# A change to a kernel

A Trainium2 kernel in raw Bass. Each change is traced through the code before it is run; then its result is given, and at the end why.

## The inputs

From the reference program:

~~~python
kernel_name = 'mk_xattn_ffn_d4_seqx_r8_1cff67'
~~~

The reference program's inputs, by name, type and shape:

~~~text
x: float32 [2, 256, 512]
ctx_4096: float32 [2, 512, 512]
mask_BxSxS2_ff0: float32 [2, 256, 512]
mask_SxS2_bk0: bool [256, 512]
L0_xattn_wq: float32 [512, 4096]
L0_xattn_wk: float32 [512, 1024]
L0_xattn_wv: float32 [512, 1024]
L0_xattn_wo: float32 [4096, 512]
L0_ffn_w12: float32 [1024, 512]
L0_ffn_b12: float32 [1024]
L0_ffn_w3: float32 [512, 512]
L0_ffn_b3: float32 [512]
L1_xattn_Wq: float32 [1536, 512]
L1_xattn_Wk: float32 [384, 512]
L1_xattn_Wv: float32 [384, 512]
L1_xattn_Wo: float32 [512, 1536]
L1_ffn_W_base: float32 [512, 512]
L1_ffn_b_base: float32 [512]
L1_ffn_W_router: float32 [8, 512]
L1_ffn_b_router: float32 [8]
L1_ffn_lora_A: float32 [8, 512, 16]
L1_ffn_lora_B: float32 [8, 16, 512]
L2_xattn_Wq: float32 [512, 4096]
L2_xattn_Wk: float32 [512, 512]
L2_xattn_Wv: float32 [512, 512]
L2_xattn_Wo: float32 [4096, 512]
L2_ffn_A: float32 [64, 16, 512]
L2_ffn_B: float32 [64, 512, 16]
L2_ffn_Wr: float32 [64, 512]
L3_xattn_w_q: float32 [512, 512]
L3_xattn_w_k: float32 [128, 512]
L3_xattn_w_v: float32 [128, 512]
L3_xattn_w_out: float32 [512, 512]
L3_ffn_W1: float32 [2048, 512]
L3_ffn_b1: float32 [2048]
L3_ffn_W2: float32 [512, 2048]
L3_ffn_b2: float32 [512]
~~~

## The kernel

This version passes the check below. Parts that the changes do not touch are left out, as marked.

~~~python
from contextlib import ExitStack
import numpy as np
import concourse.bass as bass
from concourse import mybir
ALU = mybir.AluOpType
ACT = mybir.ActivationFunctionType
AX = mybir.AxisListType
F32 = mybir.dt.float32
F32R = mybir.dt.float32r
BF16 = mybir.dt.bfloat16
F16 = mybir.dt.float16
U8 = mybir.dt.uint8
P = 128
B, SQ, SK, D = 2, 256, 512, 512
T = B * SQ
C = B * SK
DK = D // P
TT = T // P
HG = 4
# ... lines 20 to 22 left out
FFN_H = 2048
# ... lines 24 to 30 left out
        self.scale = float(hd) ** -0.5
        self.packed = hd == 96
        self.ahead = self_keys
        self.qt = 3 if self.packed else HG
# ... lines 35 to 38 left out
TILES = 2 * B * HG
UNITS = B * HG
P_SCALE, V_SCALE = 2.0 ** 15, 2.0 ** 14
V_LEAST = 1e-30
PIPE = TILES + 4
def program(nc, A, out):
    ctx = ExitStack()
    with ctx:
# ... lines 47 to 49 left out
        def at(name, shape, dt, kb):
            return nc.alloc_sbuf_tensor_at(name, shape, dt, offset=base + int(kb * KB))
        def sem(name):
            return ctx.enter_context(nc.semaphore(name))
# ... lines 54 to 57 left out
        W = {"q": [at("wq_hi", [P, 4, 512], F32R, 64), at("wq_lo", [P, 4, 512], F32R, 72)],
# ... lines 59 to 63 left out
        ident = at("ident", [P, P], F32, 116)
# ... lines 65 to 70 left out
        nmax = at("nmax", [P, TILES], F32, 116.8125)
        rsum = at("rsum", [P, TILES], F32, 116.875)
        rinv = at("rinv", [P, TILES], F32, 116.9375)
        R0 = 117.5
# ... lines 75 to 79 left out
        def attention_space(l):
# ... lines 81 to 88 left out
            s.q = [[take(f"q{i}_{n}", [P, HG, T], F32R) for n in ("hi", "lo")] for i in range(2)]
            s.k = [take("k_hi", [P, B, l.keys], F32R), take("k_lo", [P, B, l.keys], F32R)]
            s.v = take("v", [P, B, 2 * l.kt, l.hd], F16)
            s.pt = take("pt", [P, 3, 2, 2 * l.kt, P], F16)
            s.ab = take("ab", [P, 3, 2, l.keys], F16)
            s.vs = take("vs", [P, B, l.keys], F32)
            s.vab = take("vab", [P, B, 2, l.keys], F16)
            if l.rope:
                s.cos, s.sin = take("cos", [P, SK], F32), take("sin", [P, SK], F32)
                s.ra, s.rb = take("ra", [P, 2, 512], F32), take("rb", [P, 2, 512], F32)
                s.mask = take("mask", [P, TT, SK], F32)
# ... lines 100 to 111 stand in the diff
        l3o = at("l3_o", [P, 2, SQ], F32, R0 + 86)
        l3r = at("l3_r", [P, 2, SQ], F32, R0 + 88)
        vmax = at("v_max", [P, B, 2], F32, 117.03125)
        vlim = at("v_limit", [P, B], F32, 117.0625)
        vdiv = at("v_divisor", [P, B], F32, 117.09375)
        vrec = at("v_inverse", [P, 2, B], F32, 117.125)
        vout = at("v_out_scale", [P, 2, B], F32, 117.15625)
# ... lines 119 to 150 left out
        HT = FFN_H // P
        q_w2 = at("q_w2", [P, HT, D], BF16, 32)
        q_w1 = [at(f"q_w1_{i}", [P, 2, FFN_H], BF16, kb) for i, kb in enumerate((48, 96))]
# ... lines 154 to 158 left out
        q_b1 = at("q_b1", [P, HT], F32, 61.25)
# ... lines 160 to 174 left out
        w1_ints = nc.dram_tensor("first_weight_rounded", (P, DK, FFN_H), BF16, kind="Internal").ap()
        w2_ints = nc.dram_tensor("second_weight_rounded", (P, HT, D), BF16, kind="Internal").ap()
# ... lines 177 to 187 left out
        ps_s = ctx.enter_context(nc.psum_tensor("ps_s", [P, 4, 512], F32))
        ps_t = [ctx.enter_context(nc.psum_tensor(f"ps_t{i}", [P, 512], F32)) for i in range(3)]
        ps_o = ctx.enter_context(nc.psum_tensor("ps_o", [P, 512], F32))
        turn_banks = [ps_t[0], ps_t[1], ps_t[2], ps_o]
        ring = [ps_s[:, i, :] for i in range(4)]
# ... lines 193 to 195 left out
        s_lay = sem("layer_consts_in")
# ... lines 197 to 208 left out
        w_in = {r: sem(f"w_{r}_in") for r in ("q", "kv", "o", "f")}
        w_rdy = {r: sem(f"w_{r}_split") for r in ("q", "kv", "o", "f")}
# ... lines 211 to 244 left out
        s_wout = [sem("even_rounded_rows_stored"), sem("odd_rounded_rows_stored")]
        s_wback = [sem("first_weight_rounded_in"), sem("second_weight_rounded_in")]
        s_out = sem("stored")
# ... lines 248 to 252 left out
        START = {}
# ... lines 254 to 286 left out
        def load(sp, role, n, src, before, parts=P, cols=512, tiles=4):
            if before is not None:
                sp.wait_ge(w_rdy[before[0]], before[1] * 8)
            sp.dma_start(RAW[role][0:parts, 0:tiles, 0:cols], src).then_inc(w_in[role], 16)
# ... lines 291 to 301 left out
        def split(pool, role, n, used, piece, parts=P, cols=512, flat=False):
# ... lines 303 to 306 left out
            w, hi, lo = (a[:, :, :].rearrange("p a n -> p (a n)")[:, piece * cols:(piece + 1) * cols] if flat else
# ... lines 308 to 429 left out
        def hi_act(e, dst, src, g, scale=1.0):
            e.wait_ge(g_full, g + 1)
            e.activation(dst, src, ACT.Copy, scale=scale).then_inc(g_hi, 1)
        def lo_dve(e, dst, hi, src, hin, scale=1.0):
# ... lines 434 to 573 left out
        row_maxima, row_rounding = RowMaxima(), RowRounding()
        class Attention:
# ... lines 576 to 592 left out
                def job(name, g, slots):
                    kind, i = name[0].lower(), int(name[1])
                    j = Job(len(self.jobs), kind, g, i, name[0].isupper(), slots[-1])
                    self.jobs.append(j)
                    for part, k in enumerate(slots):
                        self.parts.setdefault(k, []).append((j, part))
                    self.ended.setdefault(j.end, []).append(j)
# ... lines 600 to 852 left out
            def bank(self, j):
                return (ring[3] if self.l.rope else ps_t[0][:, :], ps_t[2][:, :])[j.n % 2]
# ... lines 855 to 993 left out
                def attend(u):
                    b = u // HG % B
                    if u % HG == 0 and u // UNITS % l.kv_every == 0:
                        e.wait_ge(s_vT[b], 16 * (c.sets + u // UNITS // l.kv_every + 1))
                    for t in (2 * u, 2 * u + 1):
                        n = c.tile + t
                        e.wait_ge(s_pT[n % 3], 16 * (n // 3 + 1))
                    if u >= 1:
                        e.wait_ge(s_olo, c.unit + u)
                    o = ps_o[0:hd, 0:SQ].rearrange("p (t q) -> p t q", t=2)
                    for kk in range(l.kt):
                        mm = passes(e, o, [sp.v[:, b, part + kk, :] for part in (0, l.kt)],
                                    [sp.pt[:, u % 3, :, part + kk, :] for part in (0, l.kt)], kk == 0, kk == l.kt - 1)
                    mm.then_inc(s_pv, 1)
# ... lines 1008 to 1018 left out
            def act(self, e):
                l, c, sp = self.l, self.c, self.s
                hd = l.hd
                for k in self.slots:
# ... lines 1023 to 1044 left out
                    for kv, b in self.sets.get(k, ()):
# ... lines 1046 to 1048 left out
                        e.activation(sp.vab[0:hd, b, 0, :], sp.vs[0:hd, b, :], ACT.Copy,
                                     scale=vrec[0:hd, kv % 2, b:b + 1]).then_inc(s_va, 1)
                    if 0 <= k < self.N:
                        i = k % TILES
                        e.wait_ge(s_max, c.tile + k + 1)
                        e.activation(self.scores_out(k), self.scores_out(k), ACT.Exp, bias=nmax[:, i:i + 1],
                                     scale=-1.0 if l.rope else 1.0, accum_out=rsum[:, i:i + 1]).then_inc(s_exp, 1)
                    if self.rounding:
                        self.rounding.act_spread(e, k, self.row_piece_at, self.row_bank)
                    for j in self.ended.get(k - 2, ()):
                        if j.rope is not None:
                            e.wait_ge(s_ra, j.rope + 1)
                            e.activation(self.qk_tile(j, 0), sp.ra[:, j.rope % 2, :], ACT.Copy,
                                         scale=l.scale if j.kind == "q" else 1.0).then_inc(g_hi, 1)
                    u = self.unit_at(k)
                    if u is not None:
                        kv, b = u // UNITS // l.kv_every, u // HG % B
                        e.wait_ge(s_pv, c.unit + u + 1)
                        e.activation(self.o_planes(u, hd)[0], ps_o[0:hd, 0:SQ], ACT.Copy,
                                     scale=vout[0:hd, kv % 2, b:b + 1]).then_inc(s_ohi, 1)
            def dve(self, e, link):
                l, c, sp = self.l, self.c, self.s
                hd = l.hd
                def largest(k):
                    g, i = k // TILES, k % TILES
                    b, qt = i // (2 * HG), i % 2
# ... lines 1075 to 1081 left out
                def values_scale(j):
                    e.wait_ge(s_kept, c.kept + j.kept + 1)
                    e.tensor_reduce(vmax[0:hd, j.i, int(j.own):int(j.own) + 1], self.kept(j), AX.X, ALU.max,
                                    apply_absolute_value=True).then_inc(g_free, 1)
# ... lines 1086 to 1184 left out
        s_f0e, s_f0s, s_f0hi, s_f0lo = (sem(f"f0_{n}") for n in ("exp", "bias_negated", "hi", "lo"))
# ... lines 1186 to 1195 left out
        def f0_pool(e):
            e.wait_ge(w_in["o"], c0.o * 16 + 16)
            e.wait_ge(g_full, c0.g - 4)
            for j in range(4):
                w, hi, lo = (a[:, :, j * P:(j + 1) * P] for a in (raw_big, *W["o"]))
# ... lines 1201 to 1225 left out
        def f0_act(e):
            for j in range(4):
# ... lines 1228 to 1231 left out
                e.activation(f0_e[:, j % 2, :], ring_of(2 * j, c0), ACT.Exp, bias=f0_nb[:, j:j + 1],
                             scale=-1.0).then_inc(s_f0e, 1)
# ... lines 1234 to 1337 left out
        def f2_pe(e):
# ... lines 1339 to 1355 left out
            for half, (role, n) in enumerate((("f", 2), ("o", c2.o + 2))):
                e.wait_ge(w_rdy[role], 8 * n)
# ... lines 1358 to 1367 left out
        def f2_act(e):
            for t in range(TT):
                e.wait_ge(s_f2m, 1)
                e.activation(f2_g[:, t, :], f2_s[:, t, :], ACT.Exp, bias=f2_nm[:, t:t + 1]).then_inc(s_f2e, 1)
            for half in range(2):
                turn_act(e, c2.g + 9 + 4 * half, c2.hi + 4 * half, f2_h[half], banks_at(c2.g + 9 + 4 * half))
        def f2_dve(e, link):
            e.wait_ge(s_f2r, 1)
            e.tensor_copy(f2_tok[0:64, 0, 0, :], ps_t[0][0:64, :]).then_inc(s_f2c, 1)
# ... lines 1377 to 1400 left out
                                    ring_of(n, c2).rearrange("p (k r) -> p k r", r=16),
                                    f2_g[:, t, 32 * half:32 * half + 32].unsqueeze(2).to_broadcast([P, 32, 16]),
                                    ALU.mult).then_inc(g_free, 1)
            for half in range(2):
# ... lines 1405 to 1412 stand in the diff
                self.n, self.kind, self.blk, self.i, self.slots, self.end = n, kind, blk, i, slots, slots[-1]
                self.hi = None
            def bank(self):
                if self.n < 4 or self.n == 5:
                    return ring[self.n % 4 if self.n < 4 else 0]
                return ring[0] if self.n == L3_JOBS - 1 else ps_t[2][:, :]
        def l3_plan():
            jobs = []
# ... lines 1421 to 1427 stand in the diff
                job("q", 0, m, *([m - 7] * 4))
            in_quad("v", 1, 0, 0)
            in_quad("k", 1, 0, 1)
            for m in range(4):
                in_quad("q", 1, m, 3 + m)
            for blk in (2, 3):
                first = 8 * (blk - 1)
                in_quad("k", blk, 0, first)
                in_quad("o", blk - 2, 0, first + 2)
                in_quad("o", blk - 2, 1, first + 3)
                for m in range(4):
# ... lines 1439 to 1475 stand in the diff
            e.dma_start(raw_kv[:, :, 192:256], A["l3_wkv"][1][:, :, 128:192]).then_inc(w_in["kv"], 16)
            load(e, "q", c3.q, A["l3_wq"][0], ("o", c3.o))
            e.wait_ge(g_full, c2.g)
            e.dma_start(l3m8[:, :, :], A["l3_mask"]).then_inc(s_lay, 16)
            e.dma_start(l3sel[:, :], A["l3_sel"]).then_inc(s_lay, 16)
# ... lines 1481 to 1488 stand in the diff
                w = raw_kv[:, piece, 0:cols]
                hi, lo = W["kv"][0][:, piece, 0:cols], W["kv"][1][:, piece, 0:cols]
                e.tensor_tensor(hi, w, one[:, 0:1].to_broadcast([P, cols]), ALU.mult).then_inc(w_rdy["kv"], 1)
                e.wait_ge(w_rdy["kv"], 8 * (c3.kv + which) + 2 * piece + 1)
                e.tensor_tensor(lo, w, hi.bitcast(F32), ALU.subtract).then_inc(w_rdy["kv"], 1)
        def l3_pool_first(e):
            e.wait_ge(g_full, c2.g + 1)
# ... lines 1496 to 1502 stand in the diff
                    split_all(e, "o", c3.o, None)
                if k == 16:
                    e.wait_ge(s3["job_full"], find3["k", 1, 0].n + 1)
                    l3_split_kv(e, 1, 128)
                if k == 33:
                    e.wait_ge(s3["job_full"], find3["q", 1, 3].n + 1)
                if 33 <= k < 37:
                    split(e, "q", c3.q + 1, None, k - 33)
                if k == 82:
                    e.wait_ge(s3["job_full"], find3["o", 1, 1].n + 1)
                if 82 <= k < 86:
                    split(e, "o", c3.o + 1, None, k - 82)
                if k == 96:
                    e.wait_ge(s3["job_full"], find3["q", 3, 3].n + 1)
                if 96 <= k < 100:
                    split(e, "q", c3.q + 2, None, k - 96)
                if k % 8 == 1 and 0 <= k - 9 < N3:
                    u = (k - 9) // 8
# ... lines 1521 to 1535 stand in the diff
                    e.wait_ge(s3["scaled"], u + 1)
                    if blk >= 2:
                        e.wait_ge(s3["job_full"], find3["o", blk - 2, 1].n + 1)
# ... lines 1539 to 1549 stand in the diff
                    e.wait_ge(w_rdy["o"], 8 * (c3.o + j.blk // 2 + 1))
                e.wait_ge(s3["olo"], 4 * j.blk + part + 1)
                t = 2 * (j.blk % 2) + j.i
                mm = passes(e, o, planes(l3ot, slice(None), part, slice(t * P, (t + 1) * P)),
                            planes(W["o"], slice(None), part, slice(None)), part == 0, part == 3)
            elif j.kind == "q":
                b = j.blk % 2
                if part == 0:
                    e.wait_ge(w_rdy["q"], 8 * (c3.q + j.blk // 2 + 1))
# ... lines 1559 to 1562 left out
            else:
                b = j.blk % 2
                if part == 0:
                    e.wait_ge(w_rdy["kv"], 8 * (c3.kv + 1 + (j.kind == "k" and j.blk >= 2)))
                c = P if j.kind == "v" else 0
                mm = passes(e, o, planes(W["kv"], slice(None), part, slice(c, c + P)),
                            planes(cT, slice(None), part, slice(b * SK, (b + 1) * SK)), part == 0, part == DK - 1)
            if part == 3:
                mm.then_inc(s3["job_full"], 1)
        def l3_pe_first(e):
            for j in jobs3[0:2]:
                for part in range(4):
                    if part == 0:
                        last = c3.g - 8
# ... lines 1577 to 1612 stand in the diff
                if k % 4 == 0 and 0 <= k < N3:
# ... lines 1614 to 1643 stand in the diff
            def job_out(j):
                e.wait_ge(s3["job_full"], j.n + 1)
                if j.kind == "k":
                    if j.blk >= 2:
                        e.wait_ge(s3["S"], 32 * (j.blk - 1))
                    e.activation(l3y[j.blk % 2][0][:, :], j.bank(), ACT.Copy).then_inc(s3["job_hi"], 1)
                elif j.kind == "q":
                    if j.hi >= 2:
# ... lines 1652 to 1683 stand in the diff
                    c = k % TILES
# ... lines 1685 to 1692 stand in the diff
                    e.wait_ge(s3["job_hi"], j.hi + 1)
                    y = l3y[j.blk % 2]
                    e.tensor_tensor(y[1][:, :], j.bank(), y[0][:, :].bitcast(F32), ALU.subtract).then_inc(s3["job_out"], 1)
                elif j.kind == "q":
                    e.wait_ge(s3["job_hi"], j.hi + 1)
                    e.scalar_tensor_tensor(out=l3x[j.blk % 2][:, j.i, :], in0=j.bank()[:, 0:SQ], scalar=l3sel[:, 0:1],
                                           in1=l3t[:, j.hi % 2, :].bitcast(F32), op0=ALU.mult, op1=ALU.add)\
# ... lines 1700 to 1706 stand in the diff
                    if j.blk >= 2:
                        e.wait_ge(s3["job_out"], find3["o", j.blk - 2, j.i].n + 1)
                    e.tensor_tensor(x[:, t, :], j.bank(), x[:, t, :], ALU.add).then_inc(s3["job_out"], 1)
                    if j.blk >= 2 and t < TT - 1:
                        e.wait_ge(s3["job_out"], j.n + 1)
                        e.bn_stats(st[:, t, :], x[:, t, :])
            def largest(i):
# ... lines 1714 to 1722 stand in the diff
            e.tensor_scalar(l3selq[:, 0:1], l3sel[:, 1:2], 0.25, None, ALU.mult).then_inc(s3["sel"], 1)
# ... lines 1724 to 1746 stand in the diff
                    e.wait_ge(s3["exp"], 8 * u + 8)
# ... lines 1748 to 1763 stand in the diff
        cf = START["f3"]
        s4 = {n: sem(f"f3_{n}") for n in ("x_mask", "x_kept",
                                         "out_full", "out_kept", "int_full", "int_out", "row_full", "row_out", "largest", "diag",
                                         "x_int", "summed", "masks", "h_scaled", "h_int", "h_int_dve", "kept_max", "magnitude", "x_magnitude", "hi", "lo", "used", "acc", "finished", "added", "dequantised", "outliers_added",
                                         "x_staged")}
        INT_BEHIND = {7: 0, 9: 1, 11: 2, 12: 3, 13: 4, 14: 5}
        EARLY = len(INT_BEHIND)
        DVE_TILES = (0, 3, 6, 9, 12, 15)
# ... lines 1772 to 1801 stand in the diff
                else:
                    e.wait_ge(s4["finished"], t + 1 - sum(p < t for p in POOL_OUT))
                e.dma_start(out[t // 2, t % 2 * P:(t % 2 + 1) * P, :], x[:, t, :]).then_inc(s_out, 16)
            e.wait_ge(s_out, 16 * TT)
        def f3_split(e, cc, piece):
            role = "qo"[cc % 2]
            n = (cf.q, cf.o)[cc % 2] + cc // 2
            if piece == 0:
                e.wait_ge(w_in[role], 16 * n + 16)
            w = raw_of(cc)[:, piece, :]
            hi, lo = W[role][0][:, piece, :], W[role][1][:, piece, :]
            e.tensor_tensor(hi, w, one[:, 0:1].to_broadcast([P, 512]), ALU.mult).then_inc(w_rdy[role], 1)
            e.wait_ge(w_rdy[role], 8 * n + 2 * piece + 1)
            e.tensor_tensor(lo, w, hi.bitcast(F32), ALU.subtract).then_inc(w_rdy[role], 1)
        def f3_pool(e):
            for cc in range(1, 8):
                if cc == 1:
                    e.wait_ge(s3["job_full"], L3_JOBS)
                elif cc < 6:
                    e.wait_ge(s4["out_full"], 4 * (cc - 1))
                else:
                    e.wait_ge(s4["used"], 4 * (cc - 5))
                for piece in range(4):
                    f3_split(e, cc, piece)
# ... lines 1826 to 1836 stand in the diff
                e.activation(xT[0][:, d, :], xF[:, d, :], ACT.Copy, scale=q_mo[:, d:d + 1]).then_inc(g_hi, 1)
            for d in range(DK):
                e.wait_ge(g_full, cf.g - 4 + d + 1)
                e.activation(xF[:, d, :], last_norm_banks[d], ACT.Copy).then_inc(s4["x_kept"], 1)
# ... lines 1841 to 1843 left out
        def f3_norm_dve(e, link):
            def lo(d):
                e.wait_ge(g_hi, START["ln7"].hi + d + 1)
                e.scalar_tensor_tensor(out=xT[1][:, d, :], in0=xF[:, d, :], scalar=q_mo[:, d:d + 1],
                                       in1=xT[0][:, d, :].bitcast(F32), op0=ALU.mult, op1=ALU.subtract).then_inc(g_free, 1)
# ... lines 1849 to 1856 left out
        def f3_pe(e):
# ... lines 1858 to 1861 left out
            def spread(o, scales):
# ... lines 1863 to 1865 left out
            def out_first(j):
                chunk, role = j // 4, "qo"[(j // 4) % 2]
                if j % 4 == 0:
                    e.wait_ge(w_rdy[role], 8 * ((cf.q, cf.o)[chunk % 2] + chunk // 2 + 1))
                if j >= 2:
                    e.wait_ge(s4["out_kept"], j - 1)
                for d in range(DK):
                    if j == 0:
                        e.wait_ge(g_free, cf.g - 3 + d)
# ... lines 1875 to 1877 left out
            def int_first(j):
                if j == 0:
                    e.wait_ge(s_wback[0], 32)
# ... lines 1881 to 1887 left out
            def out_second(hb):
                cc, role = 4 + hb // 4, "qo"[(hb // 4) % 2]
# ... lines 1890 to 2086 left out
        def _(e):
# ... lines 2088 to 2107 left out
        def _(e):
# ... lines 2109 to 2140 left out
        def _(e):
# ... lines 2142 to 2161 left out
        def _(e):
# ... lines 2163 to 2189 left out
        def _(e):
            links = [0]
            def link(ins):
                links[0] += 1
                ins.then_inc(s_link, 1)
                e.wait_ge(s_link, links[0])
# ... lines 2196 to 2257 left out
    a["l3_wq"] = groups(wq.T, 2)
# ... lines 2259 to 2262 left out
    lo = (np.arange(128) % 32 >= 16).astype(np.float32)
    a["l3_sel"] = np.stack([lo * np.float32(0.25), 1 - 2 * lo], 1).astype(np.float32)
    a["f3_w1"] = groups(i["L3_ffn_W1"].T, 4)
# ... lines 2266 to 2279 left out
    A = {k[3:]: nc.dram_tensor(k, v.shape, _mybir.dt.from_np(v.dtype), kind="ExternalInput").ap() for k, v in arrays.items()}
# ... lines 2281 to 2284 left out
~~~

## The check

Each version is built for the chip and then run in the instruction-level simulator with its race detector on. The run must end, and the outputs must be finite and agree with the reference within bounds. A version can fail by a data race, a semaphore race, a deadlock, NaN or inf, wrong values, a read of memory that it has not written, or a refusal by the build. The simulator fills memory that was never written with NaN and refuses most reads of bytes that still belong to an earlier tile.

## Change 1, to the kernel above

~~~diff
--- before.py
+++ after.py
@@ -100,12 +100,18 @@
             return s
         SP = {l.name: attention_space(l) for l in (L0, L1, L2)}
         l3x = [at(f"l3_x{i}", [P, 4, SQ], F32R, R0 + 4 * i) for i in range(2)]
-        l3pt = [[at(f"l3_pt{i}_{n}", [P, 4, SQ], F32R, R0 + 8 + 8 * i + 4 * j) for j, n in enumerate(("hi", "lo"))]
-                for i in range(2)]
-        l3p = at("l3_p", [P, 6, SK], F32, R0 + 24)
+        l3pt = [at(f"l3_pt{i}", [P, 2, 8, P], F16, R0 + 8 + 4 * i) for i in range(6)]
+        l3ab = [at(f"l3_ab{i}", [P, 2, SK], F16, R0 + kb) for i, kb in enumerate((66, 68, 70, 72, 32, 34))]
+        l3ones = at("l3_ones", [P, P], F32, R0 + 64)
+        l3diag = at("l3_diag", [P, P], F32, R0 + 64.5)
+        l3vmax = at("l3_vmax", [P, B], F32, R0 + 65)
+        l3vlim = at("l3_vlimit", [P, B], F32, R0 + 65.0625)
+        l3vdiv = at("l3_vdivisor", [P, B], F32, R0 + 65.125)
+        l3vrec = at("l3_vinverse", [P, B], F32, R0 + 65.1875)
+        l3vout = at("l3_vout_scale", [P, B], F32, R0 + 65.25)
         l3ot = [at(f"l3_ot_{n}", [P, 4, T], F32R, R0 + 36 + 8 * j) for j, n in enumerate(("hi", "lo"))]
         l3rb = at("l3_rb", [P, 2, 2, P], F32, R0 + 52)
-        l3v = [at(f"l3_v{i}", [P, 4, 640], F32R, R0 + 54 + 10 * i) for i in range(2)]
+        l3v = [at(f"l3_v{i}", [P, 4, 640], F16, R0 + 54 + 5 * i) for i in range(2)]
         l3mask = at("l3_mask", [P, 2, SK], F32, R0 + 74)
         l3y = [[at(f"l3_y{i}_{n}", [P, SK], F32R, R0 + 78 + 4 * i + 2 * j) for j, n in enumerate(("hi", "lo"))]
                for i in range(2)]
@@ -1405,8 +1411,10 @@
                 turn_dve(e, c2.g + 9 + 4 * half, c2.hi + 4 * half, f2_h[half], banks_at(c2.g + 9 + 4 * half))
             add_to_x(e, 17, c2, True)
         c3 = START["l3"]
-        s3 = {n: sem(f"l3_{n}") for n in ("S", "max", "exp", "rec", "T", "thi", "tlo", "pv", "spread", "scaled", "ohi", "olo", "zero", "sel",
+        s3 = {n: sem(f"l3_{n}") for n in ("S", "max", "exp", "first_part", "second_part", "rec", "aside", "aside_free", "vhi",
+                                         "vdiag", "vscale", "pv", "spread", "scaled", "ohi", "olo", "zero", "sel",
                                          "job_full", "job_hi", "job_out")}
+        s3_crossed = [sem(f"l3_probs_crossed_{i}") for i in range(6)]
         N3 = 4 * 32
         class Job3:
             def __init__(self, n, kind, blk, i, slots):
@@ -1421,7 +1429,7 @@
             def job(kind, blk, i, *slots):
                 jobs.append(Job3(len(jobs), kind, blk, i, slots))
             def in_quad(kind, blk, i, quad):
-                job(kind, blk, i, 4 * quad, 4 * quad, 4 * quad + 1, 4 * quad + 1)
+                job(kind, blk, i, 4 * quad + 2, 4 * quad + 2, 4 * quad + 3, 4 * quad + 3)
             job("k", 0, 0, *([-9] * 4))
             job("v", 0, 0, *([-8] * 4))
             for m in range(4):
@@ -1439,37 +1447,35 @@
                     in_quad("q", blk, m, first + 4 + m)
             in_quad("o", 2, 0, 26)
             in_quad("o", 2, 1, 28)
-            job("o", 3, 0, 128, 129, 130, 134)
-            job("o", 3, 1, 131, 132, 133, 134)
+            job("o", 3, 0, 128, 129, 130, 137)
+            job("o", 3, 1, 131, 132, 133, 137)
             for i, j in enumerate(j for j in jobs if j.kind in "kq"):
                 j.hi = i
             return jobs
         jobs3 = l3_plan()
         L3_JOBS = len(jobs3)
         find3 = {(j.kind, j.blk, j.i): j for j in jobs3}
-        slots3 = range(-7, 136)
+        slots3 = range(-7, 139)
         steps3, ended3 = {}, {}
         for j in jobs3:
             for part, k in enumerate(j.slots):
                 steps3.setdefault(k, []).append((j, part))
             ended3.setdefault(j.end, []).append(j)
-        pieces3, piece_at3, lo_count3 = [], {}, []
+        aside3, aside_bank = {}, ps_t[1]
         for k in slots3:
+            for at_k, piece in ((-5, ("max", 0)), (6, ("max", 1))):
+                if k == at_k:
+                    aside3[piece] = len(aside3)
             if k % 32 == 4 and 0 <= k < N3:
-                piece_at3["v", k // 32] = len(pieces3)
-                pieces3.append("v")
+                aside3["v", k // 32] = len(aside3)
             if k % 8 == 2 and 0 <= k - 10 < N3:
-                piece_at3["r", (k - 10) // 8] = len(pieces3)
-                pieces3.append("r")
-            if 0 <= k - 2 < N3:
-                piece_at3["t", k - 2] = len(pieces3)
-                pieces3.append("t")
-        for p in range(len(pieces3)):
-            lo_count3.append(sum(x != "r" for x in pieces3[:p + 1]))
+                aside3["r", (k - 10) // 8] = len(aside3)
         def l3_tile(i):
             return i // 32, i // 8 % 4, i // 4 % 2 * 2 + i % 2, i // 2 % 2
         def l3_unit(i):
             return i // 4 * 2 + i % 2
+        def l3_bank(i):
+            return (ring[0], ring[1], ring[2], ring[3], ps_t[0][:, :])[i % 5]
         def l3_sp(e):
             e.wait_ge(w_rdy["kv"], 8 * c3.kv)
             e.dma_start(raw_kv[:, :, 0:192], A["l3_wkv"][0]).then_inc(w_in["kv"], 16)
@@ -1481,8 +1487,20 @@
             e.wait_ge(w_rdy["kv"], 8 * (c3.kv + 1))
             e.dma_start(raw_kv[:, :, 0:128], A["l3_wkv"][1][:, :, 0:128]).then_inc(w_in["kv"], 16)
             load(e, "o", c3.o, A["l3_wo"][0], ("q", c3.q + 1))
-            load(e, "q", c3.q + 1, A["l3_wq"][1], ("o", c3.o + 1))
-            load(e, "o", c3.o + 1, A["l3_wo"][1], ("q", c3.q + 2))
+            for k in range(1, N3 + 1):
+                i = k - 1
+                u = l3_unit(i)
+                e.wait_ge(s3["second_part"], i + 1)
+                if u >= 6:
+                    e.wait_ge(s3["pv"], u - 5)
+                e.dma_start_transpose(l3pt[u % 6][:, l3_tile(i)[3], :, :], l3ab[i % 6][:, :, :].rearrange("p a n -> p (a n)"))\
+                    .then_inc(s3_crossed[i % 6], 16)
+                if k == 10:
+                    load(e, "q", c3.q + 1, A["l3_wq"][1], ("o", c3.o + 1))
+                if k == 40:
+                    load(e, "o", c3.o + 1, A["l3_wo"][1], ("q", c3.q + 2))
+                if k in F3_LOADS_AT:
+                    f3_sp_ahead(e, F3_LOADS_AT.index(k))
         def l3_split_kv(e, which, cols):
             e.wait_ge(w_in["kv"], 16 * c3.kv + (32 if which == 0 else 48))
             for piece in range(4):
@@ -1496,7 +1514,8 @@
             l3_split_kv(e, 0, 256)
             split_all(e, "q", c3.q, c2.g + 5)
             for par in range(2):
-                e.memset(l3v[par][:, :, :].rearrange("p t c -> p (t c)").bitcast(F32), 0.0).then_inc(s3["zero"], 1)
+                e.memset(l3v[par][:, :, :].rearrange("p t c -> p (t c)"), 0.0).then_inc(s3["zero"], 1)
+            e.memset(l3ones[:, :], 1.0).then_inc(s3["zero"], 1)
         def l3_pool(e):
             for k in slots3:
                 if k == 0:
@@ -1521,15 +1540,15 @@
                     c = u % 2 * 8
                     e.wait_ge(s3["rec"], u + 1)
                     if u >= 2:
-                        e.wait_ge(s3["T"], piece_at3["r", u - 2] + 1)
+                        e.wait_ge(s3["aside"], aside3["r", u - 2] + 1)
                     for qt in range(2):
                         last = e.tensor_tensor(l3rb[:, u % 2, qt, :].rearrange("p (a b r) -> p a b r", b=2, r=32),
                                                rinv[:, c:c + 8].rearrange("p (a t b) -> p t a b", t=2, b=2)[:, qt, :, :].unsqueeze(3)
                                                .to_broadcast([P, 2, 2, 32]),
                                                one[:, 0:1].unsqueeze(2).unsqueeze(3).to_broadcast([P, 2, 2, 32]), ALU.mult)
                     last.then_inc(s3["spread"], 1)
-                if k % 8 == 5 and 0 <= k - 13 < N3:
-                    u = (k - 13) // 8
+                if k % 8 == 0 and 0 <= k - 16 < N3:
+                    u = (k - 16) // 8
                     blk, m, _, _ = l3_tile(8 * u)
                     b = blk % 2
                     hi, lo = [a[:, m, b * SQ:(b + 1) * SQ] for a in l3ot]
@@ -1539,11 +1558,13 @@
                     e.tensor_tensor(hi, l3o[:, u % 2, :], one[:, 0:1].to_broadcast([P, SQ]), ALU.mult).then_inc(s3["ohi"], 1)
                     e.wait_ge(s3["ohi"], u + 1)
                     e.tensor_tensor(lo, l3o[:, u % 2, :], hi.bitcast(F32), ALU.subtract).then_inc(s3["olo"], 1)
-                if k == 118:
+                if k == 120:
                     norms[7].pool_half(e, 0)
         def l3_project(e, j, part):
             if part == 0 and j.n >= 4:
                 e.wait_ge(s3["job_out"], {4: 0, 5: 1, L3_JOBS - 1: j.n - 1}.get(j.n, j.n) or 1)
+            if part == 0 and j.n == L3_JOBS - 1:
+                e.wait_ge(s3["second_part"], N3)
             o = j.bank()
             if j.kind == "o":
                 if part == 0:
@@ -1577,36 +1598,36 @@
                         e.wait_ge(g_free, last + (j.n - last) % 4 + 1)
                     l3_project(e, j, part)
         def l3_pe(e):
-            def take_turn_bank(p):
-                if p >= 2:
-                    if pieces3[p - 2] == "r":
-                        e.wait_ge(s3["thi"], p - 1)
-                    else:
-                        e.wait_ge(s3["tlo"], lo_count3[p - 2])
-                return ps_t[p % 2]
+            def take_aside(p):
+                if p:
+                    e.wait_ge(s3["aside_free"], p)
+                return aside_bank
             def scores(quad, qt):
                 blk, m, g0, _ = l3_tile(4 * quad)
                 if qt == 0 and quad % 2 == 0:
                     e.wait_ge(s3["job_out"], max(6, find3["q", blk, m].n + 1))
-                if quad:
-                    e.wait_ge(s3["max"], 4 * quad - 2 + 2 * qt)
+                pair = 2 * quad + qt
+                if pair >= 2:
+                    e.wait_ge(s3["second_part"], 2 * pair - 3)
                 for gi in range(2):
                     r = slice(32 * (g0 + gi), 32 * (g0 + gi) + 32)
                     for y in range(2):
-                        mm = e.matmul(ring[2 * qt + gi], l3x[blk % 2][r, m, qt * P:(qt + 1) * P], l3y[blk % 2][y][r, :],
+                        mm = e.matmul(l3_bank(2 * pair + gi), l3x[blk % 2][r, m, qt * P:(qt + 1) * P], l3y[blk % 2][y][r, :],
                                       start=y == 0, stop=y == 1)
                         if y == 1:
                             mm.then_inc(s3["S"], 1)
             def attend(u):
                 blk, m, g, _ = l3_tile(u // 2 * 4 + u % 2)
                 if u % 16 == 0:
-                    e.wait_ge(s3["tlo"], lo_count3[piece_at3["v", blk]])
-                e.wait_ge(s3["tlo"], lo_count3[piece_at3["t", u // 2 * 4 + 2 + u % 2]])
+                    e.wait_ge(s3["aside_free"], aside3["v", blk] + 1)
+                for i in (u // 2 * 4 + u % 2, u // 2 * 4 + u % 2 + 2):
+                    e.wait_ge(s3_crossed[i % 6], 16 * (i // 6 + 1))
                 if g == 0 and u:
                     e.wait_ge(s3["scaled"], u // 4)
                 for k in range(4):
                     for y in range(2):
-                        mm = e.matmul(ps_o[:, 0:SQ], l3v[blk % 2][:, k, g * P:(g + 1) * P], l3pt[u % 2][y][:, k, :],
+                        mm = e.matmul(ps_o[:, 0:SQ].rearrange("p (t q) -> p t q", t=2), l3v[blk % 2][:, k, g * P:(g + 1) * P],
+                                      l3pt[u % 6][:, :, 4 * y + k, :],
                                       start=g == 0 and k == 0 and y == 0, stop=g == 3 and k == 3 and y == 1)
                 mm.then_inc(s3["pv"], 1)
             for k in slots3:
@@ -1614,30 +1635,28 @@
                     scores(k // 4, 1)
                 if k % 32 == 4 and 0 <= k < N3:
                     blk = k // 32
-                    o = take_turn_bank(piece_at3["v", blk])
+                    o = take_aside(aside3["v", blk])
                     r = slice(64 * (blk // 2), 64 * (blk // 2) + 64)
                     e.wait_ge(s3["job_out"], find3["v", blk % 2, 0].n + 1)
                     for t in range(4):
                         mm = e.transpose(o[:, t * 64:(t + 1) * 64], l3vs[r, blk % 2, t * P:(t + 1) * P], ident[r, r])
-                    mm.then_inc(s3["T"], 1)
+                    mm.then_inc(s3["aside"], 1)
+                if k in (-5, 6):
+                    b = int(k == 6)
+                    o = take_aside(aside3["max", b])
+                    e.wait_ge(s3["vdiag"], b + 1)
+                    e.matmul(o[:, 0:P], l3ones[:, :], l3diag[:, :], start=True, stop=True).then_inc(s3["aside"], 1)
                 if k % 8 == 2 and 0 <= k - 10 < N3:
                     u = (k - 10) // 8
-                    o = take_turn_bank(piece_at3["r", u])
+                    o = take_aside(aside3["r", u])
                     e.wait_ge(s3["spread"], u + 1)
                     for qt in range(2):
                         mm = e.transpose(o[:, qt * P:(qt + 1) * P], l3rb[:, u % 2, qt, :], ident[:, :])
-                    mm.then_inc(s3["T"], 1)
-                if k % 4 >= 2 and 0 <= k - 6 < N3:
-                    attend((k - 6) // 4 * 2 + k % 2)
+                    mm.then_inc(s3["aside"], 1)
+                if k % 4 in (1, 2) and 0 <= k - 9 < N3:
+                    attend((k - 9) // 4 * 2 + (k - 1) % 4)
                 for j, part in steps3.get(k, ()):
                     l3_project(e, j, part)
-                if 0 <= k - 2 < N3:
-                    i = k - 2
-                    o = take_turn_bank(piece_at3["t", i])
-                    e.wait_ge(s3["exp"], i + 1)
-                    for kk in range(4):
-                        mm = e.transpose(o[:, kk * P:(kk + 1) * P], l3p[:, i % 6, kk * P:(kk + 1) * P], ident[:, :])
-                    mm.then_inc(s3["T"], 1)
                 if k % 4 == 1 and 0 <= k + 3 < N3:
                     scores((k + 3) // 4, 0)
         def l3_act(e):
@@ -1652,32 +1671,24 @@
                         e.wait_ge(s3["job_out"], jobs3[j.n - 2].n + 1)
                     e.activation(l3t[:, j.hi % 2, :], j.bank()[:, 0:SQ], ACT.Copy, scale=l3selq[:, 0:1]).then_inc(s3["job_hi"], 1)
             e.wait_ge(s3["sel"], 1)
-            e.wait_ge(s3["zero"], 2)
+            e.wait_ge(s3["zero"], 3)
             job_out(jobs3[0])
             for k in slots3:
                 if k % 32 == 5 and 0 <= k < N3:
                     blk = k // 32
-                    p = piece_at3["v", blk]
-                    e.wait_ge(s3["T"], p + 1)
+                    e.wait_ge(s3["aside"], aside3["v", blk] + 1)
+                    e.wait_ge(s3["vscale"], blk % 2 + 1)
                     if blk >= 2:
                         e.wait_ge(s3["pv"], 16 * (blk - 1))
                     e.activation(l3v[blk % 2][:, :, :].rearrange("p t (g c) -> p t g c", c=160)[:, :, :, 0:16],
-                                 ps_t[p % 2][:, 0:256].rearrange("p (t g d) -> p t g d", t=4, d=16), ACT.Copy).then_inc(s3["thi"], 1)
+                                 aside_bank[:, 0:256].rearrange("p (t g d) -> p t g d", t=4, d=16), ACT.Copy,
+                                 scale=l3vrec[:, blk % 2:blk % 2 + 1]).then_inc(s3["vhi"], 1)
                 if k % 8 == 3 and 0 <= k - 11 < N3:
                     u = (k - 11) // 8
-                    p = piece_at3["r", u]
-                    e.wait_ge(s3["T"], p + 1)
+                    e.wait_ge(s3["aside"], aside3["r", u] + 1)
                     if u >= 2:
                         e.wait_ge(s3["scaled"], u - 1)
-                    e.activation(l3r[:, u % 2, :], ps_t[p % 2][:, 0:SQ], ACT.Copy).then_inc(s3["thi"], 1)
-                if 0 <= k - 3 < N3:
-                    i = k - 3
-                    p, u, qt = piece_at3["t", i], l3_unit(i), l3_tile(i)[3]
-                    e.wait_ge(s3["T"], p + 1)
-                    if u >= 2:
-                        e.wait_ge(s3["pv"], u - 1)
-                    e.activation(l3pt[u % 2][0][:, :, qt * P:(qt + 1) * P],
-                                 ps_t[p % 2][:, :].rearrange("p (k q) -> p k q", q=P), ACT.Copy).then_inc(s3["thi"], 1)
+                    e.activation(l3r[:, u % 2, :], aside_bank[:, 0:SQ], ACT.Copy).then_inc(s3["aside_free"], 1)
                 for j in ended3.get(k - 1, ()):
                     job_out(j)
                 if 0 <= k < N3:
@@ -1685,8 +1696,12 @@
                     e.wait_ge(s3["max"], k + 1)
                     if k >= TILES:
                         e.wait_ge(s3["rec"], k // 8 - 1)
-                    e.activation(l3p[:, k % 6, :], l3p[:, k % 6, :], ACT.Exp, bias=nmax[:, c:c + 1], scale=-1.0,
-                                 accum_out=rsum[:, c:c + 1]).then_inc(s3["exp"], 1)
+                    o = l3_bank(k)
+                    e.activation(o, o, ACT.Exp, bias=nmax[:, c:c + 1], scale=-1.0, accum_out=rsum[:, c:c + 1]).then_inc(s3["exp"], 1)
+                    if k >= 6:
+                        e.wait_ge(s3_crossed[k % 6], 16 * (k // 6))
+                    e.wait_ge(s3["exp"], k + 1)
+                    e.activation(l3ab[k % 6][:, 0, :], o, ACT.Copy, scale=P_SCALE).then_inc(s3["first_part"], 1)
         def l3_dve(e, link):
             def job_out(j):
                 if j.kind == "k":
@@ -1700,7 +1715,12 @@
                         .then_inc(s3["job_out"], 1)
                 elif j.kind == "v":
                     e.wait_ge(s3["job_full"], j.n + 1)
+                    at = slice(j.blk, j.blk + 1)
+                    link(e.tensor_reduce(l3vmax[:, at], j.bank(), AX.X, ALU.max, apply_absolute_value=True))
                     e.tensor_copy(l3vs[:, j.blk, :], j.bank()).then_inc(s3["job_out"], 1)
+                    if j.blk:
+                        e.wait_ge(s3["aside"], aside3["max", 0] + 1)
+                    e.tensor_scalar(l3diag[:, :], ident[:, :], l3vmax[:, at], None, ALU.mult).then_inc(s3["vdiag"], 1)
                 else:
                     t = 2 * (j.blk % 2) + j.i
                     e.wait_ge(s3["job_full"], j.n + 1)
@@ -1714,9 +1734,8 @@
                 _, _, _, qt = l3_tile(i)
                 c = i % TILES
                 e.wait_ge(s3["S"], i + 1)
-                if i >= 6:
-                    e.wait_ge(s3["T"], piece_at3["t", i - 6] + 1)
-                e.tensor_tensor_reduce(out=l3p[:, i % 6, :], in0=ring[i % 4], in1=l3mask[:, qt, :],
+                o = l3_bank(i)
+                e.tensor_tensor_reduce(out=o, in0=o, in1=l3mask[:, qt, :],
                                        scale=-1.0, scalar=F32_MAX, op0=ALU.add, op1=ALU.min,
                                        accum_out=nmax[:, c:c + 1]).then_inc(s3["max"], 1)
             e.wait_ge(s_lay, LAY["l3"])
@@ -1724,23 +1743,32 @@
             link(e.tensor_scalar(l3mask[:, :, :], l3m8[:, :, :], -1.0, -NEG, ALU.add, ALU.mult))
             job_out(jobs3[0])
             for k in slots3:
-                if k == 122:
+                if k == 124:
                     norms[7].dve_scale(e, 0)
                 if 0 <= k < N3:
                     largest(k)
+                if 0 <= k - 1 < N3:
+                    i = k - 1
+                    a, b = (l3ab[i % 6][:, part, :] for part in (0, 1))
+                    e.wait_ge(s3["first_part"], i + 1)
+                    e.scalar_tensor_tensor(out=b, in0=l3_bank(i), scalar=P_SCALE, in1=a, op0=ALU.mult, op1=ALU.subtract)\
+                        .then_inc(s3["second_part"], 1)
+                if k in (-4, 7):
+                    at = slice(int(k == 7), int(k == 7) + 1)
+                    e.wait_ge(s3["aside"], aside3["max", at.start] + 1)
+                    e.tensor_reduce(l3vlim[:, at], aside_bank[:, 0:P], AX.X, ALU.max).then_inc(s3["aside_free"], 1)
+                    e.wait_ge(s3["aside_free"], aside3["max", at.start] + 1)
+                    link(e.tensor_scalar(l3vlim[:, at], l3vlim[:, at], V_LEAST, None, ALU.max))
+                    e.tensor_scalar(l3vout[:, at], l3vlim[:, at], 1.0 / (P_SCALE * V_SCALE), None, ALU.mult)
+                    link(e.tensor_scalar(l3vdiv[:, at], l3vlim[:, at], 1.0 / V_SCALE, None, ALU.mult))
+                    e.reciprocal(l3vrec[:, at], l3vdiv[:, at]).then_inc(s3["vscale"], 1)
                 if k % 32 == 5 and 0 <= k < N3:
-                    p = piece_at3["v", k // 32]
-                    v = l3v[k // 32 % 2][:, :, :].rearrange("p t (g c) -> p t g c", c=160)
-                    e.wait_ge(s3["thi"], p + 1)
-                    e.tensor_tensor(v[:, :, :, 16:32], ps_t[p % 2][:, 0:256].rearrange("p (t g d) -> p t g d", t=4, d=16),
-                                    v[:, :, :, 0:16].bitcast(F32), ALU.subtract).then_inc(s3["tlo"], 1)
-                if 0 <= k - 3 < N3:
-                    i = k - 3
-                    p, qt = piece_at3["t", i], l3_tile(i)[3]
-                    pt = [a[:, :, qt * P:(qt + 1) * P] for a in l3pt[l3_unit(i) % 2]]
-                    e.wait_ge(s3["thi"], p + 1)
-                    e.tensor_tensor(pt[1], ps_t[p % 2][:, :].rearrange("p (k q) -> p k q", q=P), pt[0].bitcast(F32),
-                                    ALU.subtract).then_inc(s3["tlo"], 1)
+                    blk = k // 32
+                    v = l3v[blk % 2][:, :, :].rearrange("p t (g c) -> p t g c", c=160)
+                    e.wait_ge(s3["vhi"], blk + 1)
+                    e.scalar_tensor_tensor(out=v[:, :, :, 16:32], in0=aside_bank[:, 0:256].rearrange("p (t g d) -> p t g d", t=4, d=16),
+                                           scalar=l3vrec[:, blk % 2:blk % 2 + 1], in1=v[:, :, :, 0:16],
+                                           op0=ALU.mult, op1=ALU.subtract).then_inc(s3["aside_free"], 1)
                 if k % 8 == 0 and 0 <= k - 8 < N3:
                     u = (k - 8) // 8
                     c = u % 2 * 8
@@ -1748,16 +1776,18 @@
                     if u >= 2:
                         e.wait_ge(s3["spread"], u - 1)
                     e.reciprocal(rinv[:, c:c + 8], rsum[:, c:c + 8]).then_inc(s3["rec"], 1)
-                if k % 8 == 4 and 0 <= k - 12 < N3:
-                    u = (k - 12) // 8
+                if k % 8 == 7 and 0 <= k - 15 < N3:
+                    u = (k - 15) // 8
+                    b = l3_tile(8 * u)[0] % 2
                     e.wait_ge(s3["pv"], 4 * u + 4)
-                    e.wait_ge(s3["thi"], piece_at3["r", u] + 1)
+                    e.wait_ge(s3["aside_free"], aside3["r", u] + 1)
                     if u >= 2:
                         e.wait_ge(s3["olo"], u - 1)
-                    e.tensor_tensor(l3o[:, u % 2, :], ps_o[:, 0:SQ], l3r[:, u % 2, :], ALU.mult).then_inc(s3["scaled"], 1)
+                    e.scalar_tensor_tensor(out=l3o[:, u % 2, :], in0=ps_o[:, 0:SQ], scalar=l3vout[:, b:b + 1], in1=l3r[:, u % 2, :],
+                                           op0=ALU.mult, op1=ALU.mult).then_inc(s3["scaled"], 1)
                 for j in ended3.get(k - 1, ()):
                     job_out(j)
-                if k == 117:
+                if k == 119:
                     e.wait_ge(s3["job_out"], find3["o", 2, 1].n + 1)
                     norms[7].dve_stats(e, link, 0)
             e.wait_ge(s3["job_out"], L3_JOBS)
@@ -1772,30 +1802,35 @@
         POOL_OUT = (0, 2)
         def raw_of(cc):
             return RAW["f"] if cc >= 2 and cc % 2 == 0 else RAW["o"]
+        F3_LOADS_AT = (72, 88, 102)
+        def f3_load_chunk(e, cc):
+            src = A["f3_w1"][cc] if cc < 4 else A["f3_w2"][cc - 4]
+            e.dma_start(raw_of(cc)[:, :, :], src).then_inc(w_in["qo"[cc % 2]], 16)
+        def f3_sp_ahead(e, step):
+            if step == 0:
+                e.wait_ge(s3["job_full"], find3["k", 3, 0].n + 1)
+                e.dma_start(q_b1[:, :], A["f3_b1"]).then_inc(s_lay, 16)
+                for stored in s_wout:
+                    e.wait_ge(stored, 8 * row_rounding.pieces)
+                for i in range(2):
+                    e.dma_start(q_w1[i][:, :, :], w1_ints[:, 2 * i:2 * i + 2, :]).then_inc(s_wback[0], 16)
+            elif step == 1:
+                e.wait_ge(w_rdy["o"], 8 * cf.o)
+                f3_load_chunk(e, 0)
+                e.dma_start(q_w2[:, :, :], w2_ints).then_inc(s_wback[1], 16)
+            else:
+                e.wait_ge(w_rdy["q"], 8 * (cf.q + 1))
+                f3_load_chunk(e, 1)
         def f3_sp(e):
-            def load_chunk(cc):
-                src = A["f3_w1"][cc] if cc < 4 else A["f3_w2"][cc - 4]
-                e.dma_start(raw_of(cc)[:, :, :], src).then_inc(w_in["qo"[cc % 2]], 16)
-            e.wait_ge(s3["job_full"], find3["k", 3, 0].n + 1)
-            e.dma_start(q_b1[:, :], A["f3_b1"]).then_inc(s_lay, 16)
-            for stored in s_wout:
-                e.wait_ge(stored, 8 * row_rounding.pieces)
-            for i in range(2):
-                e.dma_start(q_w1[i][:, :, :], w1_ints[:, 2 * i:2 * i + 2, :]).then_inc(s_wback[0], 16)
-            e.wait_ge(w_rdy["o"], 8 * cf.o)
-            load_chunk(0)
-            e.dma_start(q_w2[:, :, :], w2_ints).then_inc(s_wback[1], 16)
-            e.wait_ge(w_rdy["q"], 8 * (cf.q + 1))
-            load_chunk(1)
             e.wait_ge(g_full, cf.g)
-            load_chunk(2)
+            f3_load_chunk(e, 2)
             e.dma_start(q_b2[:, :], A["f3_b2"]).then_inc(s_lay, 16)
             e.wait_ge(w_rdy["o"], 8 * (cf.o + 1))
-            load_chunk(3)
+            f3_load_chunk(e, 3)
             for cc in range(4, 8):
                 role = "qo"[cc % 2]
                 e.wait_ge(w_rdy[role], 8 * ((cf.q, cf.o)[cc % 2] + cc // 2))
-                load_chunk(cc)
+                f3_load_chunk(e, cc)
             for t in range(TT):
                 if t in POOL_OUT:
                     e.wait_ge(s4["added"], POOL_OUT.index(t) + 1)
@@ -1826,11 +1861,10 @@
             for i, t in enumerate(POOL_OUT):
                 e.wait_ge(s4["dequantised"], i + 1)
                 e.tensor_tensor(x[:, t, :], x[:, t, :], q_c[:, t, :], ALU.add).then_inc(s4["added"], 1)
-        out_bank = [ps_t[1 - piece_at3["t", N3 - 1] % 2][:, :], ps_t[piece_at3["t", N3 - 1] % 2][:, :]]
+        out_bank = [ps_t[0][:, :], ps_t[1][:, :]]
         int_bank = [ps_t[2][:, :], ps_o[:, :]]
         acc_i = [ps_t[0][:, :], ps_t[1][:, :], ps_t[2][:, :], ps_o[:, :]]
-        last_turn = piece_at3["t", N3 - 1] % 2
-        last_norm_banks = [ring[1], ring[2], ring[3], ps_t[last_turn][:, :]]
+        last_norm_banks = [ring[1], ring[2], ring[3], ps_t[1][:, :]]
         def f3_norm_act(e):
             def hi(d):
                 e.wait_ge(s4["x_mask"], 2 * d + 2)
~~~

### Trace

1. Hunks in order.
   - Buffers: `l3pt` becomes six F16 [P,2,8,P]. `l3ab` is six F16 [P,2,SK]. `l3ones`, `l3diag` and the `l3v*` scalars are new, `l3v` is F16, and `l3p` goes.
   - Semaphores: `T/thi/tlo` give way to `first_part, second_part, aside, aside_free, vhi, vdiag, vscale` and six `s3_crossed`.
   - Plan: quad jobs move to slots 4q+2 and 4q+3, the last `o` parts to 137, `slots3` ends at 138. Scores rotate over ring[0..3] and ps_t[0]; ps_t[1] is the aside bank.
   - SP: a transpose per tile, with weight and f3 loads inside the loop.
   - Pool: memsets and moved slots. PE: new waits, a max matmul, F16 attend. ACT/DVE: in-place scores, P split, V scaling.
   - f3: SP work is split; `out_bank` and `last_norm_banks` are fixed.

2. Space. An `l3pt` is 2·8·128·2 = 4096 B, so six fill R0+8..32. `l3ab` is 2048 B each: 66..74 and 32..36. `l3v` is 4·640·2 = 5120 B: 54..64. Ones take 64..64.5, diag 64.5..65, scalars end below 65.3. `l3ot` starts at 36 and the mask at 74. No overlap, and all of it lies inside the old `l3pt`/`l3p`/`l3v` spans.

3. Score banks. Pair p writes tiles 2p and 2p+1, whose banks held 2p-5 and 2p-4. The wait `second_part >= 2*pair - 3` means tile 2p-4 is finished. Pair 2: tile 5 takes ring[0] after count 1 (tile 0). Pair 63: tiles 126 and 127, count 123 (tile 122). `second_part` follows `first_part`, which follows Exp and the maximum, so both engines' reads have ended. Tile 0 in ring[0] follows job 5 by `job_out >= 6`.

4. First use of `ps_t[0]` and `ps_t[1]`: could a norm 6 reader remain? The PE waits on `vdiag` or `job_out`, which DVE raises after norm 6. DVE also waited on `job_hi`, raised by ACT after its norm 6 work. Both readers are covered.

5. `l3ones`: the PE at slot -5 waits only for `vdiag`. Pool's memset gives `zero` = 3; ACT waits for 3 before `job_out(jobs3[0])`; DVE waits for that `job_hi` before the v job and `vdiag`. The chain is complete, and `zero` also covers the `l3v` pads.

6. Aside order: max0=0 (k=-5), v0=1 (4), max1=2 (6), r0=3 (10), then by slot. `take_aside(p)` waits for `aside_free >= p`. Each piece frees once: DVE for max and v, ACT for r. Since piece p+1 starts only after p is freed, the two incrementing engines are ordered. `l3diag` is rewritten for v1 only after `aside >= 1`.

7. V scale. `l3vmax` is reduced from the v bank before its `job_out`, and `link` makes it readable as a scalar. The ones matmul puts all 128 maxima on each partition. `vlim`, then `vdiv`, then `vrec` are linked; ACT waits for `vscale`, and DVE inherits it through `vhi`. `vout` precedes a linked instruction and is read at slot 15. Batch is `blk % 2` throughout. Values stay at 16384 and probabilities at 32768, below the F16 maximum, and 1/(P_SCALE·V_SCALE) restores them.

8. P path, tile i. ACT writes part 0 after `s3_crossed[k % 6] >= 16*(k//6)`, the transpose of k-6. DVE writes part 1 after `first_part`. SP waits for `second_part`, and for u>=6 for `pv >= u-5`, so unit u-6 has read its buffer. The Trainium skill's DMA page requires the full 16 and warns of two in-flight DMAs sharing a semaphore; here the next DMA on a semaphore depends on ACT having seen the previous one finish. All these transposes are issued from SP, one stream. Input 128×1024 F16 gives chunks 0..3 high and 4..7 low, matching `4 * y + k`. F16 meets F16 in the matmul.

9. Attend slots: k=9 gives u=0 (tiles 0,2), k=10 u=1 (1,3), k=30 u=11 (21,23), k=134 u=63 (125,127). DVE scales group u at 8u+15 needing pv 4u+4, whose last unit is at PE 8u+14. That PE slot has needed at most `second_part` 8u+13, produced at DVE slot 8u+13. Then Pool runs at 8u+16 and the next group's attend at 8u+17 waits for `scaled`. No cycle.

10. r path: `rec` at DVE 8u+8, `spread` at Pool 8u+9, PE 8u+10, ACT 8u+11, consumer 8u+15. Forward only. V for blk 1: PE 36, DVE 37, first attend u=16 at k=41. V for blk 2 waits for pv 16.

11. Output jobs: blk 0 needs olo 4 (Pool 40) for slots 42 and 46; blk 1 Pool 72 for 74; blk 2 Pool 104 for 106; blk 3 part 2 needs olo 15 (Pool 128) at 130, part 3 olo 16 (Pool 136) at 137. `job_out` runs at 138, inside the range. The last job uses ring[0] after `second_part >= 128`.

12. SP stalls. Load at k=10 feeds Pool 33. At k=40 SP waits for Pool 33..36, which need `rec` 4 (tiles to 31). At 72 it waits for k3 (PE 67). At 88 it waits for Pool 82..85, which need job o(1,1) at PE 79. At 102 it waits for Pool 96..99, which need the chunk issued at 88, PE 95 and `rec` 12. Each dependency uses tiles SP has already transposed, so a deadlock is not found.

13. Removed waits. `nmax` reuse after 16 tiles is still covered, since DVE waited for `first_part` of earlier tiles. `l3x` and `l3y` waits are unchanged. Norm 7 moves to 119/120/124; o(2,1) is out at DVE 116.

14. f3 banks: ring[1..3] and ps_t[0] are covered by `second_part` 128. ps_t[1] last held r15; olo 16 implies `scaled` 16, after `aside_free` for r15. The old pairing, where the last norm bank equals `out_bank[1]`, is kept.

15. Operands: DVE instructions take one PSUM tensor each, PSUM writes are fp32, and Pool touches only SBUF. Ten net semaphores are added; the total is in left-out lines, so it cannot be formed.

16. No fault is found. The riskiest new access is the reuse of `l3ab` under asynchronous transposes, closed by `e.wait_ge(s3_crossed[k % 6], 16 * (k // 6))`; bank reuse is closed by `2 * pair - 3`. Left-out lines carry the remaining risk. The forecast is a pass.

Verdict before the run: it passes the check (chance of passing: 80 in 100).

### Result

The version passed the check. It also gave the right result on a Trainium2 chip.

## Why change 1 passed

A near version failed with a data race:

~~~text
PsumBankConflict: PSUM bank conflict (core 0): DVE READ(ps_o) and the earlier PE WRITE(ps_o) both use PSUM bank 7, partitions 0-31, and nothing orders them: the earlier instruction is PE instruction #7767 and engine DVE is only synchronized with PE instructions through #7746.
Prior Instruction I-13939 :  PE Matmult out=[dt.float32@ps_o_set:[[512, 128], [1, 256]]] in=[dt.float16@l3_pt0_117_set+256:[[2048, 128], [1024, 2], [1, 128]], dt.float16@l3_v0_139_set+1280:[[2560, 128], [1, 128]]] start_tensor_calc=False stop_tensor_calc=False tile_size=(128, 128) tile_position=(0, 0) 
[cut]
~~~

From that version to this one:

~~~diff
--- before.py
+++ after.py
@@ -1462,5 +1462,5 @@
                 steps3.setdefault(k, []).append((j, part))
             ended3.setdefault(j.end, []).append(j)
-        aside3, aside_bank = {}, ps_o[:, SQ:512]
+        aside3, aside_bank = {}, ps_t[1]
         for k in slots3:
             for at_k, piece in ((-5, ("max", 0)), (6, ("max", 1))):
@@ -1476,5 +1476,5 @@
             return i // 4 * 2 + i % 2
         def l3_bank(i):
-            return (ring[0], ring[1], ring[2], ring[3], ps_t[0][:, :], ps_t[1][:, :])[i % 6]
+            return (ring[0], ring[1], ring[2], ring[3], ps_t[0][:, :])[i % 5]
         def l3_sp(e):
             e.wait_ge(w_rdy["kv"], 8 * c3.kv)
@@ -1559,5 +1559,5 @@
                     e.wait_ge(s3["ohi"], u + 1)
                     e.tensor_tensor(lo, l3o[:, u % 2, :], hi.bitcast(F32), ALU.subtract).then_inc(s3["olo"], 1)
-                if k == 118:
+                if k == 120:
                     norms[7].pool_half(e, 0)
         def l3_project(e, j, part):
@@ -1608,6 +1608,6 @@
                     e.wait_ge(s3["job_out"], max(6, find3["q", blk, m].n + 1))
                 pair = 2 * quad + qt
-                if pair >= 3:
-                    e.wait_ge(s3["second_part"], 2 * (pair - 3) + 2)
+                if pair >= 2:
+                    e.wait_ge(s3["second_part"], 2 * pair - 3)
                 for gi in range(2):
                     r = slice(32 * (g0 + gi), 32 * (g0 + gi) + 32)
@@ -1744,5 +1744,5 @@
             job_out(jobs3[0])
             for k in slots3:
-                if k == 122:
+                if k == 124:
                     norms[7].dve_scale(e, 0)
                 if 0 <= k < N3:
@@ -1788,5 +1788,5 @@
                 for j in ended3.get(k - 1, ()):
                     job_out(j)
-                if k == 117:
+                if k == 119:
                     e.wait_ge(s3["job_out"], find3["o", 2, 1].n + 1)
                     norms[7].dve_stats(e, link, 0)
~~~

The easiest place to break is where V scaling, reciprocal transposes and attend share PSUM. `aside3, aside_bank = {}, ps_t[1]` gives the side work a bank of its own. To free it, `l3_bank` uses five banks, `% 5`, with `second_part >= 2 * pair - 3`.

The near version had `ps_o[:, SQ:512]`, the other half of the bank that `attend` writes. The message reports a DVE read and a PE write in bank 7. Its PE operands, `l3_pt0` +256 and `l3_v0` +1280, fit k=2, y=0, g=0.

The likely pair is u=0 (PE slot 9) against batch 1's `tensor_reduce(l3vlim...)` (DVE slot 7). Besides the transposes of tiles 0 and 2, `attend(0)` waits only for `aside_free` 2, which is v0's; the max read brings it to 3, and PE waits for 3 only at slot 10. PE's last need from DVE's tile stream is `second_part` 7, or 6 in the near version, met before that reduce.

The rule, from the Trainium skill's PSUM page and the message: two engines may not access one bank and quadrant unordered, even at disjoint columns. In this layer `ps_o` now has only attend writes and the scaled read, ordered by `pv` and `scaled`.

The trace in hindsight. The forecast was right. Steps 6 and 9 decided it: one ordered chain for the aside bank, another (`pv`, `scaled`) for `ps_o`. They never say that the two must be separate banks, though step 1 names `ps_t[1]` as the aside bank. Step 16 calls `l3ab` reuse the riskiest access; the near version broke on bank sharing instead.

The slots, the `second_part` counts and the ten net semaphores recount correctly. Step 15's semaphore total and the norm 6 work in step 4 rest partly on left-out lines. The pass settles the doubts over semaphore total, transpose reuse and the SP loads, for this schedule in the simulator; the chip run also gave the right result.

To carry over. When side work on one engine is placed in PSUM next to an accumulator written by TensorE, check whole banks rather than columns, and look for a wait between each read of one half and each write of the other.
